# A change to a kernel

A Trainium2 kernel in Tile. Each change is traced through the code before it is run; then its result is given, and at the end why.

## The inputs

From the reference program:

~~~python
kernel_name = 'mk_seq_postln_d1_jaxref_r4_1a40e1'
_drawn_inputs = setup_inputs
def setup_inputs(seed: int=0):
    np.random.seed(seed)
    _w = jnp.asarray
    def _L0_attn_setup():
        import jax, jax.numpy as jnp
        import numpy as np
        import math
        B, N, E, D = (4, 2048, 256, 64)
        key = jax.random.key(seed)
        kx, kq, kk, kv, ko = jax.random.split(key, 5)
        x = jax.random.normal(kx, (B, N, E), dtype=jnp.float32)
        wq = jnp.sign(jax.random.normal(kq, (D, E), dtype=jnp.float32)) / math.sqrt(E)
        wk = jnp.sign(jax.random.normal(kk, (D, E), dtype=jnp.float32)) / math.sqrt(E)
        wv = jnp.sign(jax.random.normal(kv, (D, E), dtype=jnp.float32)) / math.sqrt(E)
        wo = jnp.sign(jax.random.normal(ko, (E, D), dtype=jnp.float32)) / math.sqrt(D)
        return {'x': x, 'wq': wq, 'wk': wk, 'wv': wv, 'wo': wo}
    _L0_attn_in = _L0_attn_setup()
    def _L0_ffn_setup():
        import jax, jax.numpy as jnp
        import numpy as np
        D_IN, D_HID = (256, 1024)
        def _ternary(key, shape):
            return jax.random.randint(key, shape, -1, 2).astype(jnp.float32)
        def _tlin(x, w, s):
            return jnp.einsum('bsi,oi->bso', x, w) * s
        key = jax.random.key(seed)
        ks = jax.random.split(key, 12)
        inv = lambda fan: 1.0 / np.sqrt(fan).astype(np.float32)
        return {'x': jax.random.normal(ks[0], (4, 512, D_IN), dtype=jnp.float32), 'w1_w': _ternary(ks[1], (D_HID, D_IN)), 'w1_s': jax.random.uniform(ks[2], (D_HID,), dtype=jnp.float32) * inv(D_IN), 'w2_w': _ternary(ks[3], (D_HID, D_IN)), 'w2_s': jax.random.uniform(ks[4], (D_HID,), dtype=jnp.float32) * inv(D_IN), 'h1_w': _ternary(ks[5], (D_HID, D_HID)), 'h1_s': jax.random.uniform(ks[6], (D_HID,), dtype=jnp.float32) * inv(D_HID), 'h2_w': _ternary(ks[7], (D_HID, D_HID)), 'h2_s': jax.random.uniform(ks[8], (D_HID,), dtype=jnp.float32) * inv(D_HID), 'w3_w': _ternary(ks[9], (D_IN, D_HID)), 'w3_s': jax.random.uniform(ks[10], (D_IN,), dtype=jnp.float32) * inv(D_HID)}
    _L0_ffn_in = _L0_ffn_setup()
    _d = {'L0_attn_x': _L0_attn_in['x'], 'L0_attn_wq': _L0_attn_in['wq'], 'L0_attn_wk': _L0_attn_in['wk'], 'L0_attn_wv': _L0_attn_in['wv'], 'L0_attn_wo': _L0_attn_in['wo'], 'L0_ffn_w1_w': _L0_ffn_in['w1_w'], 'L0_ffn_w1_s': _L0_ffn_in['w1_s'], 'L0_ffn_w2_w': _L0_ffn_in['w2_w'], 'L0_ffn_w2_s': _L0_ffn_in['w2_s'], 'L0_ffn_h1_w': _L0_ffn_in['h1_w'], 'L0_ffn_h1_s': _L0_ffn_in['h1_s'], 'L0_ffn_h2_w': _L0_ffn_in['h2_w'], 'L0_ffn_h2_s': _L0_ffn_in['h2_s'], 'L0_ffn_w3_w': _L0_ffn_in['w3_w'], 'L0_ffn_w3_s': _L0_ffn_in['w3_s']}
    _x0 = _d['L0_attn_x']
    _d['L0_attn_x'] = jax.random.normal(jax.random.fold_in(jax.random.key(seed), 1), (1, 4096, 256), dtype=_x0.dtype)
    del _x0
    return _d
def setup_inputs(seed=0):
    import zlib
    import numpy as np
    out = dict(_drawn_inputs(seed))
    spreads = {}
    factors = {'L0_ffn_w1_w': 8.0,
     'L0_ffn_w1_s': 8.0,
     'L0_ffn_w2_w': 8.0,
     'L0_ffn_w2_s': 8.0,
     'L0_ffn_h1_w': 8.0,
     'L0_ffn_h1_s': 8.0,
     'L0_ffn_h2_w': 8.0,
     'L0_ffn_h2_s': 8.0,
     'L0_ffn_w3_w': 8.0,
     'L0_ffn_w3_s': 8.0}
    for name, (base, spread) in spreads.items():
        noise = np.random.default_rng([zlib.crc32(name.encode()), seed]).standard_normal(out[name].shape)
        drawn = base * np.exp(spread * noise) if base else spread * noise
        out[name] = jnp.asarray(drawn.astype(out[name].dtype))
    for name, factor in factors.items():
        out[name] = (out[name] * factor).astype(out[name].dtype)
    return out
~~~

## The kernel

This version passes the check below.

~~~python
import functools
import math
from collections import deque
from contextlib import ExitStack
import concourse.bass as bass
import concourse.tile as tile
from concourse import mybir
from concourse.masks import make_identity
from concourse._compat import with_exitstack
F32 = mybir.dt.float32
FR = mybir.dt.float32r
BF = mybir.dt.bfloat16
I32 = mybir.dt.int32
AF = mybir.ActivationFunctionType
ALU = mybir.AluOpType
AX = mybir.AxisListType
PSUM = bass.MemoryType.PSUM
DRAM = bass.MemoryType.DRAM
P = 128
B = 32
NTOK = 4096
E = 256
D = 64
H = 1024
T = 512
NT = NTOK // T
NP = NT // 2
NS = T // P
KE = E // P
KH = H // P
HK = KH // 2
EPS = 1e-5
WARM = 6
CSCALE = math.sqrt(3.0 / D)
SPREAD = 2.0**5
S1, S2, S3, S4, A11, A12, A22 = range(7)
AGAIN = [getattr(mybir.EngineType, e) for e in ("Activation", "PE", "DVE", "SP")]
@with_exitstack
def block_kernel(ctx: ExitStack, tc: tile.TileContext, a: dict, out: bass.AP):
    nc = tc.nc
    cp = ctx.enter_context(tc.tile_pool(name="const", bufs=1))
    def const(name, shape, dt=F32):
        return cp.tile(shape, dt, tag=name, name=name)
    s1 = const("s1", [P, KH])
    s2 = const("s2", [P, KH])
    hs1 = const("hs1", [P, KH])
    hs2 = const("hs2", [P, KH])
    s3 = const("s3", [P, E])
    ident = const("ident", [P, P])
    mhalf = const("mhalf", [P, NS])
    once = const("once", [P, 1])
    ones = const("ones", [P, 1])
    row = const("row", [1, P])
    eps = const("eps", [P, 1])
    inexact = const("inexact", [P, 2])
    m2hi = const("m2hi", [P, E], FR)
    m2lo = const("m2lo", [P, E], FR)
    flag = const("flag", [1, 1], I32)
    def rstd_of(pool, mv, tag, n=NS):
        r = pool.tile([P, NS], F32, tag=f"r{tag}", name=f"r{tag}")
        nc.vector.tensor_scalar(r[:, :n], mv[:, :n, 1], EPS, None, ALU.add)
        nc.gpsimd.tensor_tensor(r[:, :n], r[:, :n], mhalf[:, :n], ALU.pow)
        return r
    fast = ExitStack()
    fast.enter_context(tc.manual_schedule())
    dp = fast.enter_context(tc.tile_pool(name="dram", bufs=1, space=DRAM))
    bp = fast.enter_context(tc.tile_pool(name="banks", bufs=1, space=PSUM))
    wp = fast.enter_context(tc.tile_pool(name="weights", bufs=1))
    p1 = fast.enter_context(tc.tile_pool(name="one", bufs=1))
    p2 = fast.enter_context(tc.tile_pool(name="two", bufs=2))
    p3 = fast.enter_context(tc.tile_pool(name="three", bufs=3))
    bank = [bp.tile([P, T], F32, tag=f"bank{i}", name=f"bank{i}") for i in range(8)]
    al = [bank[i] for i in (6, 7, 4, 5)]
    be = [bank[i] for i in (0, 1, 2, 3)]
    ring = [(bank[4], bank[5]), (bank[0], bank[1]), (bank[2], bank[3])]
    aux = [bank[6], bank[7]]
    def weight(name, shape):
        return wp.tile(shape, FR, tag=name, name=name)
    w1 = weight("w1", [P, KE, H])
    w2 = weight("w2", [P, KE, H])
    w3 = weight("w3", [P, KH, E])
    stacks = weight("stk", [P, NT, T])
    stk = [stacks[:, t, :] for t in range(NT)]
    fb = [wp.tile([P, HK, T], F32, tag=f"f{i}", name=f"f{i}") for i in range(6)]
    ops = [(weight(f"hi{i}", [P, HK, T]), weight(f"lo{i}", [P, HK, T])) for i in range(3)]
    xT = wp.tile([P, 2, KE, T], F32, tag="xT", name="xT")
    sw = [
        dp.tile([7, 2, P, HK, T // 2], F32, tag=f"sw{i}", name=f"sw{i}") for i in range(2)
    ]
    x2 = {}
    def load_x(t, then=lambda d: None):
        x = p2.tile([P, NS, E], F32, tag="x", name=f"x{t}")
        for g in range(NS // 2):
            c = slice(2 * g, 2 * g + 2)
            then(nc.sync.dma_start(out=x[:, c, :], in_=a["x"][t][:, c, :]))
        return x
    def attention_out(t, banks=aux, begun=()):
        ps = []
        for g in range(NS // 2):
            po = banks[g].rearrange("p (j e) -> p j e", j=2)
            for i, m in enumerate((m2hi, m2lo)):
                for j in range(2):
                    q = stk[t][:, (2 * g + j) * P : (2 * g + j + 1) * P]
                    nc.tensor.matmul(
                        po[:, j, :], q, m, start=(i == 0 and j == 0 and g not in begun),
                        stop=(i == 1 and j == 1), skip_group_check=True,
                    )
            ps.append(po)
        return ps
    def norm_stats(us, mv, s0):
        st = p2.tile([P, 2, 6], F32, tag="bn", name="bn")
        for j, u in enumerate(us):
            nc.vector.bn_stats(st[:, j, :], u)
        for j in range(len(us)):
            nc.vector.bn_aggr(mv[:, s0 + j, :], st[:, j, :])
    def attend_norm(t, x, ps, pool, summed=()):
        def total(s):
            return ps[s // 2][:, s % 2, :] if s // 2 in summed else x[:, s, :]
        mv = p2.tile([P, NS, 2], F32, tag="mv1", name=f"mv1_{t}")
        y = pool.tile([P, NS, E], F32, tag=f"x2_{t // 2 % 2}", name=f"x2_{t}", bufs=2)
        r = {}
        x2[t] = y
        def add(g, j=slice(0, 2)):
            u = x[:, 2 * g : 2 * g + 2, :][:, j, :]
            nc.vector.tensor_tensor(u, u, ps[g][:, j, :], ALU.add)
        def stats(g):
            norm_stats([total(2 * g + j) for j in range(2)], mv, 2 * g)
        def root(g):
            r[g] = rstd_of(p2, mv[:, 2 * g : 2 * g + 2, :], "a", 2)
        def norm(s, engine=nc.vector):
            engine.tensor_scalar(
                y[:, s, :], total(s), mv[:, s, 0:1],
                r[s // 2][:, s % 2 : s % 2 + 1], ALU.subtract, ALU.mult,
            )
        def norm_on_act(minus):
            for s in range(NS):
                nc.scalar.activation(
                    y[:, s, :], x[:, s, :], AF.Identity, bias=minus[:, s : s + 1], scale=1.0
                )
                nc.scalar.activation(
                    y[:, s, :], y[:, s, :], AF.Identity, scale=r[s // 2][:, s % 2 : s % 2 + 1]
                )
        def minus_mean():
            m = p2.tile([P, NS], F32, tag="mm", name=f"mm{t}")
            nc.vector.tensor_scalar(m, mv[:, :, 0], -1.0, None, ALU.mult)
            return m
        norm.on_act = norm_on_act, minus_mean
        return add, stats, root, norm
    def turn_on_pe(t, slot):
        hi, lo = slot
        j = t % 2
        def turn(s0, s1):
            for s in range(s0, s1):
                for k in range(KE):
                    nc.tensor.transpose(
                        aux[k][:, s * P : (s + 1) * P], x2[t][:, s, k * P : (k + 1) * P], ident
                    )
        def split(s0, s1):
            c = slice(s0 * P, s1 * P)
            for k in range(KE):
                h = hi[:, 2 * j + k, c]
                nc.scalar.copy(h, aux[k][:, c])
                nc.vector.tensor_tensor(
                    lo[:, 2 * j + k, c], aux[k][:, c], h.bitcast(F32), ALU.subtract
                )
        return turn, split
    moves = deque()
    def move_blocks(t, x):
        n = P // B
        for k in range(KE):
            c = xT[:, t % 2, k, :].rearrange("p (s t) -> p s t", s=NS)
            for i in range(n):
                for q in range(n):
                    moves.append(
                        functools.partial(
                            (nc.sync, nc.gpsimd)[len(moves) % 2].dma_start,
                            out=c[i * B : (i + 1) * B, :, q * B : (q + 1) * B],
                            in_=x[q * B : (q + 1) * B, :, k * P + i * B : k * P + (i + 1) * B],
                        )
                    )
    def move(n):
        for _ in range(min(n, len(moves))):
            moves.popleft()()
    taken = [1]
    def next_slot():
        s = ops[taken[0] % 3]
        taken[0] += 1
        return s
    def convert(src):
        hi, lo = next_slot()
        for h in range(2):
            c = slice(2 * h, 2 * h + 2)
            nc.scalar.copy(hi[:, c, :], src[:, c, :])
            nc.vector.tensor_tensor(
                lo[:, c, :], src[:, c, :], hi[:, c, :].bitcast(F32), ALU.subtract
            )
        return hi, lo
    MOVES = 14
    FILL = {2: 2.0, 3: 4.0, 4: 1.5, 5: 3.5}
    PLACE = {A11: (0, 0), A12: (HK, 0), A22: (HK, T)}
    ORDER = [A11, A12, S2, S1, S3, A22, S4]
    wanted = deque((p, layer, m, h) for p in range(NP) for layer in range(2) for m in ORDER for h in range(2))
    held = deque()
    HELD = 5
    def block(layer, m, h):
        k0, o0 = PLACE[m]
        c = slice(o0 + h * T // 2, o0 + (h + 1) * T // 2)
        return a[f"h{layer + 1}"][:, k0 : k0 + HK, c]
    copies = deque((layer, m, h) for layer in range(2) for m in PLACE for h in range(2))
    products = [0]
    COPY = (1, 2, *range(8, 14), *range(15, 19))
    def copy():
        layer, m, h = copies.popleft()
        nc.sync.dma_start(out=sw[layer][m, h], in_=block(layer, m, h))
    def fetch(most=HELD):
        while wanted and len(held) < most:
            p, layer, m, h = wanted.popleft()
            w = p1.tile([P, HK, T // 2], FR, tag="ws", name=f"ws{m}", bufs=HELD)
            if p == 0 and m in PLACE:
                nc.gpsimd.dma_start(out=w, in_=block(layer, m, h))
            else:
                nc.sync.dma_start(out=w.bitcast(F32), in_=sw[layer][m, h])
            held.append(w)
    def product(ps, part, start):
        for h in range(2):
            w = held.popleft()
            for o in range(2):
                for k in range(HK):
                    for i in range(2):
                        nc.tensor.matmul(
                            ps[2 * h + o], w[:, k, o * P : (o + 1) * P], part[i][:, k, :],
                            start=start and k == 0 and i == 0, stop=k == HK - 1 and i == 1,
                            skip_group_check=True,
                        )
        fetch()
        products[0] += 1
        if products[0] in COPY:
            copy()
        move(MOVES)
    def plus(dst, u, v, op=ALU.add, engine=nc.vector):
        engine.tensor_tensor(dst, u, v, op)
    background = deque()
    owed = [0.0]
    checks_due = [0]
    for_act = deque()
    def fill(us):
        if checks_due[0] > 0:
            checks_due[0] -= 1
            check_job()
            if not isinstance(us, list):
                us -= 1.4
        if isinstance(us, list):
            for _, job in us:
                job()
            return
        owed[0] = min(owed[0] + us, us)
        while background and owed[0] > 0:
            cost, job = background.popleft()
            owed[0] -= cost
            job()
        if not background:
            owed[0] = 0.0
    def square_layer(xb, first, sc, tail, spare, ahead=None):
        ba, bb, bc, bd, b5, b6 = xb
        def gelu(dst, src, o):
            nc.scalar.activation(dst, src, AF.Gelu, scale=sc[:, o : o + 1])
        def both(h):
            c = slice(2 * h, 2 * h + 2)
            plus(ba[:, c], bb[:, c], ba[:, c], ALU.subtract)
            plus(b5[:, c], bd[:, c], ba[:, c], ALU.subtract)
        def c11(o):
            plus(b6[:, o], b6[:, o], be[o])
            gelu(b6[:, o], b6[:, o], o)
        def c22(o):
            plus(bb[:, o], bb[:, o], be[o])
            gelu(bb[:, o], bb[:, o], HK + o)
        def c12(o):
            plus(ba[:, o], ba[:, o], be[o])
            gelu(ba[:, o], ba[:, o], o)
        both(0)
        product(al, first[0], True)
        tail()
        both(1)
        t2 = convert(b5)
        for h in range(2):
            c = slice(2 * h, 2 * h + 2)
            plus(bb[:, c], bd[:, c], bb[:, c], ALU.subtract)
        for o in range(HK):
            nc.scalar.copy(b6[:, o], al[o])
        product(be, first[1], True)
        t1 = convert(ba)
        for h in range(2):
            c = slice(2 * h, 2 * h + 2)
            plus(bc[:, c], bc[:, c], b5[:, c], ALU.subtract)
        for o in range(HK):
            c11(o)
        product(al, t2, False)
        t3 = convert(bb)
        fill(spare[2])
        for o in range(HK):
            nc.scalar.copy(ba[:, o], al[o])
        product(be, t1, True)
        t4 = convert(bc)
        fill(spare[3])
        if for_act:
            for_act.popleft()()
        product(al, t3, False)
        x22 = convert(bd)
        fill(spare[4])
        for o in range(HK):
            nc.scalar.copy(bb[:, o], al[o])
        if for_act:
            for_act.popleft()()
        for o in range(HK):
            c22(o)
        product(al, t4, False)
        n1 = convert(b6)
        fill(spare[5])
        for o in range(HK):
            gelu(b5[:, o], al[o], HK + o)
        product(be, x22, False)
        n2 = convert(b5)
        if ahead:
            ahead(bb)
        for o in range(3):
            c12(o)
        return (b6, ba, b5, bb, bc, bd), (n1, n2), functools.partial(c12, 3)
    att = ExitStack()
    q1 = att.enter_context(tc.tile_pool(name="att1", bufs=1))
    q2 = att.enter_context(tc.tile_pool(name="att2", bufs=2))
    wkv = q1.tile([P, KE, P], F32, tag="wkv", name="wkv")
    wo = q1.tile([P, E], F32, tag="wo", name="wo")
    es = q1.tile([P, 2, D], F32, tag="es", name="es")
    WHOLE = 4
    V = 3 * D
    wvkq = q1.tile([P, KE, V], FR, tag="wvkq", name="wvkq")
    wq1 = q1.tile([P, KE, D], F32, tag="wq1", name="wq1")
    xt = [fb[t // 2][:, 2 * (t % 2) : 2 * (t % 2) + 2, :] for t in range(NT)]
    last = {}
    nc.scalar.dma_start(out=wkv, in_=a["wkv"])
    for k, queue in enumerate((nc.sync, nc.scalar)):
        queue.dma_start(out=xt[0][:, k, :], in_=a["xt"][0][:, k, :])
    for t in range(1, NT):
        last[t] = nc.sync.dma_start(out=xt[t], in_=a["xt"][t])
        if t == WHOLE - 1:
            nc.sync.dma_start(out=wq1, in_=a["wq"][:, :, :D])
    make_identity(nc, ident)
    nc.gpsimd.memset(mhalf, -0.5)
    nc.gpsimd.memset(ones, 1.0)
    nc.gpsimd.memset(row, 1.0)
    nc.gpsimd.memset(eps, EPS)
    nc.scalar.activation(once, mhalf[:, :1], AF.Silu)
    nc.scalar.copy(wvkq[:, :, : 2 * D], wkv)
    def exact(i, src, c):
        nc.vector.scalar_tensor_tensor(
            xT[:, 0, :, c], src, 0.0, wvkq[:, :, c].bitcast(F32),
            ALU.add, ALU.not_equal, accum_out=inexact[:, i : i + 1],
        )
    exact(0, wkv, slice(0, 2 * D))
    nc.vector.tensor_copy(wvkq[:, :, 2 * D :], wq1)
    exact(1, wq1, slice(2 * D, V))
    def raw_blocks(layer, k, raw, queue=nc.sync):
        w = a[f"h{layer + 1}"]
        return [
            queue.dma_start(
                out=raw[:, 2 * j : 2 * j + 2, :].rearrange("p b o -> p (b o)"),
                in_=w[:, k + j * HK, :],
            )
            for j in range(2)
        ]
    def sums(layer, k, raw):
        a11, a21, a12, a22 = (raw[:, i, :].bitcast(F32) for i in range(4))
        if layer == 0 and k < 2:
            so = [
                p1.tile([P, HK, T // 2], FR, tag="ws", name=f"so{layer}", bufs=HELD)
                .rearrange("p k o -> p (k o)").rearrange("p (m o) -> p m o", m=2)
                for _ in range(2)
            ]
        else:
            so = [
                p1.tile([P, 2, T], FR, tag="so", name=f"so{layer}", bufs=2) for _ in range(2)
            ]
        v = [s[:, i, :] for s in so for i in range(2)]
        def store(i):
            nc.gpsimd.dma_start(
                out=sw[layer][2 * i : 2 * i + 2, :, :, k, :].rearrange("m h p o -> p m h o"),
                in_=so[i].bitcast(F32).rearrange("p m (h o) -> p m h o", h=2),
            )
        def first():
            plus(v[0], a21, a22)
            plus(v[1], v[0].bitcast(F32), a11, ALU.subtract)
            store(0)
        def second():
            plus(v[2], a11, a21, ALU.subtract)
            plus(v[3], a12, v[1].bitcast(F32), ALU.subtract)
            store(1)
        return first, second
    xTr = xT.rearrange("p j k t -> p (j k) t")
    raws = fb[4], fb[5], xTr, fb[3]
    xs = {}
    _, last["raw0"] = raw_blocks(0, 0, raws[0])
    xs[0] = load_x(0)
    for name, dst in (("s1", s1), ("s2", s2), ("hs1", hs1), ("hs2", hs2)):
        nc.sync.dma_start(out=dst, in_=a[name])
    def after(d, t):
        tc.add_manual_dep(
            d.ins, last[t].ins.name,
            mybir.DependencyInfo(mybir.DependencyClass.Sync, mybir.DependencyReason.DATA),
            reason="after what is needed first",
        )
    for j in range(2):
        after(nc.gpsimd.dma_start(out=wo[j * D : (j + 1) * D], in_=a["wo"]), 5)
    for c in (slice(0, H // 2), slice(H // 2, H)):
        d = nc.gpsimd.dma_start(out=w1[:, :, c], in_=a["w1"][:, :, c])
        if not c.start:
            after(d, "raw0")
        last.setdefault("w1", d)
        last["w2"] = nc.gpsimd.dma_start(out=w2[:, :, c], in_=a["w2"][:, :, c])
    xs[1] = load_x(1, lambda d: after(d, "w1"))
    raw_blocks(0, 1, raws[1])
    nc.sync.dma_start(out=s3, in_=a["s3"].partition_broadcast(P))
    after(raw_blocks(0, 2, raws[2])[0], "w2")
    turn_of_acc = [3]
    def acc():
        turn_of_acc[0] += 1
        return bank[(turn_of_acc[0] - 1) % 6]
    pw = acc()
    for _ in range(WARM):
        nc.tensor.matmul(
            pw, nc.const_aps.tensor(1.0, [P, P], BF), nc.const_aps.tensor(1.0, [P, T], BF),
            start=True, stop=True,
        )
    pe, pm = bank[4][:, :D], bank[4][:, E:]
    xh, xl, kv, pq = {}, {}, {}, {}
    home = [
        p1.tile([P, 2, T], F32, tag=tag, name=f"kv_{tag}", bufs=bufs)
        for tag, bufs in (("ws", HELD), ("so", 2), ("so", 2))
    ]
    def kv_place(t):
        if t < 2:
            kv[t] = q2.tile([P, NS, P], F32, tag="kv", name=f"kv{t}")
        else:
            kv[t] = home[t // 2 - 1][:, t % 2, :].rearrange("p (s c) -> p s c", s=NS)
    def keys_values(t):
        x = xt[t]
        pk = acc().rearrange("p (s c) -> p s c", s=NS)
        for k in range(KE):
            for s in range(NS):
                nc.tensor.matmul(
                    pk[:, s, :], x[:, k, s * P : (s + 1) * P], wkv[:, k, :],
                    start=(k == 0 and s == 0), stop=(k == KE - 1 and s == NS - 1),
                    skip_group_check=True,
                )
        kv_place(t)
        nc.scalar.copy(kv[t], pk)
    def with_queries(t):
        kv_place(t)
        q = stk[t].rearrange("p (s i d) -> p s i d", s=NS, i=2)
        for g in range(2):
            ps = acc()[:, : 2 * V].rearrange("p (s c) -> p s c", s=2)
            for j in range(2):
                s = 2 * g + j
                for i, part in enumerate((xh[t], xl[t])):
                    for k in range(KE):
                        nc.tensor.matmul(
                            ps[:, j, :], part[:, k, s * P : (s + 1) * P], wvkq[:, k, :],
                            start=(i == 0 and k == 0), stop=(i == 1 and k == KE - 1),
                        )
            c = slice(2 * g, 2 * g + 2)
            nc.scalar.copy(kv[t][:, c, :], ps[:, :, : 2 * D])
            nc.scalar.copy(q[:, c, 0, :], ps[:, :, 2 * D :])
            nc.vector.tensor_tensor(
                q[:, c, 1, :], ps[:, :, 2 * D :], q[:, c, 0, :].bitcast(F32), ALU.subtract
            )
            yield
    def turn_queries(t, ps):
        for s in range(NS):
            c = slice(s * P, (s + 1) * P)
            nc.tensor.transpose(ps[:, c], stk[t][:, c].bitcast(F32), ident)
        pq[t] = ps
    def put_queries(t):
        nc.scalar.copy(stk[t], pq[t])
    places = [
        tuple(x[:, 2 * j : 2 * j + 2, :] for x in pair) for pair in ops for j in range(2)
    ]
    def halves(t):
        xh[t], xl[t] = places[t - WHOLE]
        n = 2 if t in (WHOLE, NT - 1) else 1
        for h in range(n):
            c = slice(h * T // n, (h + 1) * T // n)
            nc.scalar.copy(xh[t][:, :, c], xt[t][:, :, c])
            nc.vector.tensor_tensor(
                xl[t][:, :, c], xt[t][:, :, c], xh[t][:, :, c].bitcast(F32), ALU.subtract
            )
    def energy(t):
        for s in range(NS):
            h = slice(D * (s % 2), D * (s % 2 + 1))
            nc.tensor.matmul(
                pe[h], kv[t][:, s, :D], kv[t][:, s, D:P],
                start=(t == 0 and s < 2), stop=(t == NT - 1 and s >= NS - 2),
            )
    def queries(t, ps):
        pq[t] = ps
        for k in range(KE):
            for j in range(2):
                nc.tensor.matmul(
                    ps[j * D : (j + 1) * D], wq1[:, k, :],
                    xt[t][:, k, j * T // 2 : (j + 1) * T // 2],
                    start=(k == 0), stop=(k == KE - 1),
                )
    def stack(t):
        sides = [slice(j * D, (j + 1) * D) for j in range(2)]
        halves = [stk[t][:, j * T // 2 : (j + 1) * T // 2] for j in range(2)]
        for s, h in zip(sides, halves):
            nc.scalar.copy(h[s], pq[t][s])
        for s, o, h in zip(sides, sides[::-1], halves):
            nc.vector.tensor_tensor(h[o], pq[t][s], h[s].bitcast(F32), ALU.subtract)
    early = [*sums(0, 0, raws[0]), *sums(0, 1, raws[1])]
    for t in range(3):
        keys_values(t)
    halves(4)
    keys_values(3)
    halves(5)
    for t in range(WHOLE, NT):
        for g, _ in enumerate(with_queries(t)):
            if t == WHOLE:
                halves(6 + g)
    queries(0, bank[1][:, :E])
    early[0]()
    stack(0)
    for t in range(NT):
        energy(t)
    nc.scalar.mul(es, pe.unsqueeze(1).to_broadcast([P, 2, D]), CSCALE)
    early[1]()
    first_sum = bank[0].rearrange("p (j e) -> p j e", j=2)
    def with_x(j):
        nc.tensor.matmul(
            first_sum[:, j, :], ident, xs[0][:, j, :], start=(j == 0), stop=False,
            skip_group_check=True,
        )
    with_x(0)
    nc.tensor.matmul(pm, es.rearrange("e c d -> e (c d)"), wo, start=True, stop=True)
    nc.scalar.copy(m2hi, pm)
    nc.vector.tensor_tensor(m2lo, pm, m2hi.bitcast(F32), ALU.subtract)
    with_x(1)
    po = attention_out(0, (bank[0], aux[1]), (0,))
    for t, ps in ((4, bank[5]), (5, bank[2])):
        turn_queries(t, ps)
        put_queries(t)
    queries(1, bank[1][:, E:])
    add, stats, root, norm = attend_norm(0, xs[0], po, p2, (0,))
    stats(0)
    root(0)
    for j in range(2):
        add(1, j)
    norm(0)
    norm(1)
    slot = next_slot()
    turn, split = turn_on_pe(0, slot)
    turn(0, 2)
    stack(1)
    split(0, 2)
    stats(1)
    root(1)
    norm(2)
    norm(3)
    def gate_products(ps, w, o, slot, j, c=slice(0, T)):
        for k in range(KE):
            for i, part in enumerate(slot):
                nc.tensor.matmul(
                    ps[:, c], w[:, k, o * P : (o + 1) * P], part[:, 2 * j + k, c],
                    start=(k == 0 and i == 0), stop=(k == KE - 1 and i == 1),
                )
    def first_products(two, o, slot, c):
        for i, part in enumerate(slot):
            for k in range(KE):
                for ps, w in two:
                    nc.tensor.matmul(
                        ps[:, c], w[:, k, o * P : (o + 1) * P], part[:, k, c],
                        start=(k == 0 and i == 0), stop=(k == KE - 1 and i == 1),
                    )
    def gate(i, xb):
        j, o = divmod(i, KH)
        pa, pb = ring[i % 3]
        g = xb[2 * (o // HK) + j][:, o % HK]
        nc.scalar.activation(g, pa, AF.Silu, scale=s1[:, o : o + 1])
        nc.vector.scalar_tensor_tensor(g, pb, s2[:, o : o + 1], g, ALU.mult, ALU.mult)
    steps = {}
    xb = (fb[0], fb[1], fb[2], fb[3], fb[4], fb[5])
    first_products([*zip(ring[0], (w1, w2))], 0, slot, slice(0, T // 2))
    turn_queries(6, bank[3])
    put_queries(6)
    queries(2, bank[2][:, :E])
    queries(3, bank[2][:, E:])
    turn_queries(7, bank[3])
    put_queries(7)
    turn(2, 4)
    split(2, 4)
    first_products([*zip(ring[1], (w1, w2))], 1, slot, slice(0, T // 2))
    stack(2)
    stack(3)
    for o in range(2):
        for ps, w in zip(ring[o], (w1, w2)):
            gate_products(ps, w, o, slot, 0, slice(T // 2, T))
    att.close()
    late = fast.enter_context(tc.tile_pool(name="late", bufs=2))
    po = attention_out(1)
    add, stats, root, norm = attend_norm(1, xs[1], po, p2)
    raw_blocks(0, 3, raws[3])
    nc.gpsimd.dma_start(out=w3, in_=a["w3"])
    gate(0, xb)
    add(0)
    gate(1, xb)
    add(1)
    turn, split = turn_on_pe(1, slot)
    for i in range(2, 2 * KH):
        for ps, w in zip(ring[i % 3], (w1, w2)):
            gate_products(ps, w, i % KH, slot, i // KH)
        gate(i, xb)
        if i == 2:
            for g in range(2):
                stats(g)
                root(g)
            early[2]()
            early[3]()
        if i == 3:
            for s in range(NS):
                norm(s)
        if i == 5:
            turn(0, 4)
            split(0, 4)
        if i in (11, 14):
            t = 2 + i // 14
            steps[t] = attend_norm(t, xs[t], attention_out(t), late)
            steps[t][0](0)
            steps[t][0](1)
        if i == 4:
            first = [convert(xb[0])]
        if i == 8:
            first.append(convert(xb[2]))
        if i in (6, 7, 9, 10):
            if i in (6, 9):
                later = sums(0, i // 3, raws[i // 3])
            later[i % 3]()
        if i == 7:
            raw_blocks(1, 0, xTr, nc.gpsimd)
            xs[2] = load_x(2)
            xs[3] = load_x(3)
        if i in (4, 14):
            fetch(4 if i == 4 else HELD)
        if i == 14:
            raw_blocks(1, 1, stacks[:, 0:4, :], nc.gpsimd)
    later_raws = xTr, stacks[:, 0:4, :]
    def second_sums(k):
        both = []
        def begin():
            both.extend(sums(1, k, later_raws[k % 2]))
            both[0]()
        def end():
            both[1]()
            if k + 2 < HK:
                raw_blocks(1, k + 2, later_raws[k % 2], nc.gpsimd)
        return [(1.4, begin), (1.4, end)]
    CH = 1024
    checks = [
        (a[n], w, w.shape[1] * w.shape[2]) for n, w in (("w1", w1), ("w2", w2), ("w3", w3))
    ]
    pieces = [
        (src, w, c, min(CH, n - c)) for src, w, n in checks for c in range(0, n, CH)
    ] + [(a[n], None, c, CH) for n in ("h1", "h2") for c in range(0, KH * H, CH)]
    assert all(n <= CH for *_, n in pieces)
    ND = len(pieces) + 4
    differ = p1.tile([P, ND], F32, tag="differ", name="differ")
    mag = p1.tile([P, 2], F32, tag="mag", name="mag")
    mag3 = p1.tile([P, 2, 2], F32, tag="mag3", name="mag3")
    magr = p1.tile([P, 2, 2], FR, tag="magr", name="magr")
    def stage(i):
        src, w, c, n = pieces[i]
        st = p1.tile([P, CH], F32, tag="so", name="stage", bufs=2)
        nc.gpsimd.dma_start(out=st[:, :n], in_=src.rearrange("p k o -> p (k o)")[:, c : c + n])
        return st
    def compare(i, st):
        src, w, c, n = pieces[i]
        if w is not None:
            nc.vector.scalar_tensor_tensor(
                st[:, :n], st[:, :n], 0.0,
                w.rearrange("p k o -> p (k o)")[:, c : c + n].bitcast(F32),
                ALU.add, ALU.not_equal, accum_out=differ[:, i : i + 1],
            )
            return
        layer = int(src is a["h2"])
        m = mag[:, layer : layer + 1]
        if c == 0:
            nc.vector.tensor_reduce(m, st, AX.X, ALU.max, apply_absolute_value=True)
            nc.vector.tensor_scalar(mag3[:, layer, 0:1], m, 1.0, None, ALU.mult)
            nc.vector.tensor_scalar(mag3[:, layer, 1:2], m, 3.0, None, ALU.mult)
            nc.vector.tensor_copy(magr[:, layer, :], mag3[:, layer, :])
            nc.vector.tensor_tensor(
                differ[:, ND - 4 + 2 * layer : ND - 2 + 2 * layer], mag3[:, layer, :],
                magr[:, layer, :].bitcast(F32), ALU.not_equal,
            )
        sg = stacks[:, 0:2, :].rearrange("p t q -> p (t q)")
        nc.scalar.sign(sg, st)
        nc.vector.scalar_tensor_tensor(
            st, sg.bitcast(F32), m, st, ALU.mult, ALU.not_equal, accum_out=differ[:, i : i + 1]
        )
    mvo = p1.tile([P, NT * NS, 2], F32, tag="mvo", name="mvo")
    def last_products(i, part, s):
        ps = (al, be)[i // 2][s]
        k0 = (0, HK, HK, 0)[i]
        for k in range(HK):
            for q in range(2):
                nc.tensor.matmul(
                    ps[:, :E], part[q][:, k, s * P : (s + 1) * P], w3[:, k0 + k, :],
                    start=i % 2 == 0 and k == 0 and q == 0,
                    stop=i % 2 == 1 and k == HK - 1 and q == 1, skip_group_check=True,
                )
    def scaled(t, s):
        ps = (al, be)[t % 2][s]
        d = p2.tile([P, E], F32, tag="d", name=f"d{t}", bufs=4)
        nc.vector.tensor_tensor(d, ps[:, :E], s3, ALU.mult)
        return d
    def take(t, s, engine=nc.gpsimd):
        y = x2[t]
        engine.tensor_tensor(y[:, s, :], y[:, s, :], scaled(t, s), ALU.add)
    def out_norm(t):
        y = x2[t]
        r = {}
        def root(ss):
            norm_stats([y[:, s, :] for s in ss], mvo[:, t * NS : (t + 1) * NS, :], ss[0])
            rs = rstd_of(
                p3, mvo[:, t * NS + ss[0] : t * NS + ss[-1] + 1, :], "o", len(ss)
            )
            r.update({s: rs[:, i : i + 1] for i, s in enumerate(ss)})
        def norm(s, engine=nc.vector):
            engine.tensor_scalar(
                y[:, s, :], y[:, s, :], mvo[:, t * NS + s, 0:1], r[s],
                ALU.subtract, ALU.mult,
            )
        def store(s0, s1, queue=nc.sync):
            queue.dma_start(out=out[t][:, s0:s1, :], in_=y[:, s0:s1, :])
        return root, norm, store
    def end_jobs(t, engine=nc.gpsimd, queue=nc.gpsimd):
        root, norm, store = out_norm(t)
        def half(s):
            root([s, s + 1])
            for i in (s, s + 1):
                norm(i, engine)
            if s:
                store(0, NS, queue)
        return [(1.3, functools.partial(half, s)) for s in (0, 2)]
    def attend_jobs(t, on_act=False):
        add, stats, root, norm = steps[t]
        def half(g):
            stats(g)
            root(g)
            if on_act:
                if g:
                    norms, minus = norm.on_act
                    for_act.append(functools.partial(norms, minus()))
                return
            for s in (2 * g, 2 * g + 1):
                norm(s, nc.gpsimd)
        def turn(s):
            for i in (s, s + 1):
                nc.vector.transpose(xs[t][:, i, :], x2[t][:, i, :])
            if s:
                move_blocks(t, xs[t])
                if on_act:
                    move(len(moves))
        return (
            [(1.3, functools.partial(half, g)) for g in range(2)],
            [(0.8, functools.partial(turn, s)) for s in (0, 2)],
        )
    staged = deque()
    def next_check():
        i = next_check.done
        if len(staged) == 2 or (staged and staged[-1][0] == len(pieces) - 1):
            compare(*staged.popleft())
        if next_check.done < len(pieces):
            staged.append((i, stage(i)))
            next_check.done += 1
    next_check.done = 0
    check_job = next_check
    most = p1.tile([P, 4], F32, tag="most", name="most")
    low, high, fine, some = (most[:, i : i + 1] for i in range(4))
    ok = p1.tile([P, NT * NS], F32, tag="ok", name="ok")
    def bounds(step):
        if step == 0:
            nc.vector.tensor_reduce(some, mvo[:, : (NT - 2) * NS, 1], AX.X, ALU.max)
        if step == 1:
            nc.tensor.transpose(aux[0][:1, :P], some, ident)
            nc.vector.tensor_reduce(most[:1, 3:4], aux[0][:1, :P], AX.X, ALU.max)
        if step == 2:
            nc.tensor.matmul(aux[1][:, :1], row, most[:1, 3:4], start=True, stop=True)
            nc.vector.tensor_scalar(low, aux[1][:, :1], 1.0 / SPREAD, None, ALU.mult)
            nc.vector.tensor_scalar(high, aux[1][:, :1], SPREAD, None, ALU.mult)
        if step == 3:
            assert next_check.done == len(pieces) and not staged
            nc.vector.tensor_reduce(some, differ, AX.X, ALU.add)
            for i in range(2):
                plus(some, some, inexact[:, i : i + 1])
            nc.vector.tensor_scalar(fine, some, 0.0, None, ALU.is_le)
            n = (NT - 2) * NS
            within(ok[:, :n], mvo[:, :n, 1], fine)
    def within(dst, var, so_far):
        nc.vector.tensor_scalar(dst, var, low, so_far, ALU.is_ge, ALU.mult)
        nc.vector.scalar_tensor_tensor(dst, var, high, dst, ALU.is_le, ALU.mult)
    called = [0]
    def ask(n):
        n = min(n, len(pieces) + 2 - called[0])
        checks_due[0] += n
        called[0] += n
    made = {}
    def ahead(src):
        hi, lo = made[2] = stacks[:, :HK, :], stacks[:, HK:, :]
        for h in range(2):
            c = slice(2 * h, 2 * h + 2)
            nc.scalar.copy(hi[:, c, :], src[:, c, :])
            nc.gpsimd.tensor_tensor(
                lo[:, c, :], src[:, c, :], hi[:, c, :].bitcast(F32), ALU.subtract
            )
    for p in range(NP):
        ta, tb = 2 * p, 2 * p + 1
        if p > 0:
            first = []
            ask(1)
            for i in range(2 * KH):
                for ps, w in zip(ring[i % 3], (w1, w2)):
                    gate_products(ps, w, i % KH, slot, i // KH)
                if i == 0:
                    take(tb - 2, 0)
                    take(tb - 2, 1)
                if i == 1:
                    take(tb - 2, 2)
                    take(tb - 2, 3)
                gate(i, xb)
                if i in (2, 3, 5):
                    fill(1.2)
                if i in (4, 8):
                    first.append(convert(xb[0 if i == 4 else 2]))
                if p + 1 < NP and i in (6, 11):
                    t = ta + 2 + int(i == 11)
                    steps[t] = attend_norm(
                        t, xs[t], attention_out(t), (p2, late)[(p + 1) % 2]
                    )
                    steps[t][0](0)
                    steps[t][0](1)
                if i in (9, 10, 12, 13):
                    fill(1.2)
                if p == NP - 1 and i in (11, 13, 15):
                    bounds((i - 11) // 2)
        spare = [FILL, FILL]
        if p + 1 < NP:
            (a0, a1), (a2, a3) = attend_jobs(ta + 2, p == 0)
            (b0, b1), (b2, b3) = attend_jobs(tb + 2, p == 0)
            if p == 0:
                spare = [
                    {2 + k: second_sums(k) for k in range(HK)},
                    {2: [a0, a1], 3: [b0, b1], 4: [a2, a3], 5: [b2, b3]},
                ]
            else:
                background.extend((a0, a1, b0, b1, a2, a3, b2, b3))
        tail = lambda: None
        for layer, sc in enumerate((hs1, hs2)):
            if p + layer > 0:
                ask(4 if p else 1)
            if p == NP - 1 and layer == 1:
                background.append((1.4, functools.partial(bounds, 3)))
            xb, first, tail = square_layer(
                xb, first, sc, tail, spare[layer],
                ahead if p == NP - 1 and layer == 1 else None,
            )
        while background:
            background.popleft()[1]()
        if p == NP - 1:
            break
        for s in range(NS):
            last_products(0, first[0], s)
        move(MOVES)
        tail()
        made[2] = convert(xb[3])
        for s in range(NS):
            last_products(1, first[1], s)
        move(MOVES)
        made[3] = convert(xb[1])
        nc.scalar.activation(once, mhalf[:, :1], AF.Silu)
        for s in range(NS):
            take(ta, s)
        for i in (2, 3):
            for s in range(NS):
                last_products(i, made[i], s)
            if i == 2:
                move(len(moves))
                made[4] = convert(xTr)
        if p + 2 < NP:
            xs[ta + 4] = load_x(ta + 4)
            xs[tb + 4] = load_x(tb + 4)
        slot = made[4]
        xb = (xb[4], xb[5], xb[0], xb[2], xb[3], xb[1])
        background.extend(end_jobs(ta))
        background.extend(end_jobs(tb))
    def minus_mean(t, ss):
        nm = p3.tile([P, 2], F32, tag="minus", name="minus")
        n = t * NS + ss[0]
        nc.vector.tensor_scalar(
            nm[:, : len(ss)], mvo[:, n : n + len(ss), 0], -1.0, None, ALU.mult
        )
        return [nm[:, i : i + 1] for i in range(len(ss))]
    def norm_on_act(t, s, minus, r):
        y = x2[t][:, s, :]
        nc.scalar.activation(y, y, AF.Identity, bias=minus, scale=1.0)
        nc.scalar.activation(y, y, AF.Identity, scale=r)
    def statistics(t, ss):
        norm_stats([x2[t][:, s, :] for s in ss], mvo[:, t * NS : (t + 1) * NS, :], ss[0])
    def roots(t, ss):
        rs = rstd_of(p3, mvo[:, t * NS + ss[0] : t * NS + ss[-1] + 1, :], "o", len(ss))
        return [(m, rs[:, i : i + 1]) for i, m in enumerate(minus_mean(t, ss))]
    def root_on_act(t, s):
        var, r, e = (p3.tile([P, 1], F32, tag=n, name=n) for n in ("var", "rr", "re"))
        mv = mvo[:, t * NS + s, 1:2]
        nc.scalar.activation(r, mv, AF.Sqrt, bias=eps)
        nc.vector.tensor_scalar(var, mv, EPS, None, ALU.add)
        return r, [
            functools.partial(nc.vector.reciprocal, r, r),
            functools.partial(nc.vector.scalar_tensor_tensor, e, r, var, r, ALU.mult, ALU.mult),
            functools.partial(nc.vector.tensor_scalar, e, e, -0.5, 1.5, ALU.mult, ALU.add),
            functools.partial(nc.vector.tensor_tensor, r, r, e, ALU.mult),
        ]
    def store(t, s0, s1):
        nc.sync.dma_start(out=out[t][:, s0:s1, :], in_=x2[t][:, s0:s1, :])
    g, v = nc.gpsimd, nc.vector
    for s in range(NS):
        for i in range(2):
            last_products(i, first[i], s)
    tail()
    take(ta, 0, g)
    take(ta, 1, g)
    made[3] = convert(xb[1])
    nc.scalar.activation(once, ones, AF.Sqrt)
    tc.mark_branch_hint_location("again", "LikelyTaken", engines=AGAIN)
    for s in range(NS):
        for i in (2, 3):
            last_products(i, made[i], s)
    take(ta, 2, g)
    statistics(ta, [0, 1])
    ra = roots(ta, [0, 1])
    for s in range(2):
        norm_on_act(ta, s, *ra[s])
    store(ta, 0, 2)
    take(ta, 3, g)
    statistics(ta, [2])
    take(tb, 0, g)
    statistics(ta, [3])
    ra = roots(ta, [2, 3])
    for s in range(2):
        norm_on_act(ta, 2 + s, *ra[s])
    store(ta, 2, 4)
    d = scaled(tb, 1)
    statistics(tb, [0])
    (r0,) = roots(tb, [0])
    y = x2[tb][:, 1, :]
    nc.vector.tensor_tensor(y, y, d, ALU.add)
    norm_on_act(tb, 0, *r0)
    statistics(tb, [1])
    (r1,) = roots(tb, [1])
    take(tb, 2, v)
    norm_on_act(tb, 1, *r1)
    store(tb, 0, 2)
    n = (NT - 1) * NS
    y, u = x2[tb][:, 2, :], x2[tb][:, 3, :]
    statistics(tb, [2])
    r, steps2 = root_on_act(tb, 2)
    (m,) = minus_mean(tb, [2])
    nc.scalar.activation(y, y, AF.Identity, bias=m, scale=1.0)
    d = scaled(tb, 3)
    steps2[0]()
    v.tensor_tensor(u, u, d, ALU.add)
    steps2[1]()
    st = p2.tile([P, 2, 6], F32, tag="bn", name="bn")
    nc.vector.bn_stats(st[:, 0, :], u)
    steps2[2]()
    steps2[3]()
    nc.vector.bn_aggr(mvo[:, n + 3, :], st[:, 0, :])
    nc.scalar.activation(y, y, AF.Identity, scale=r)
    store(tb, 2, 3)
    r, steps3 = root_on_act(tb, 3)
    within(ok[:, n - NS :], mvo[:, n - NS :, 1], fine)
    steps3[0]()
    nc.vector.tensor_reduce(some, ok, AX.X, ALU.min)
    steps3[1]()
    pf = bank[7][:1, :1]
    nc.tensor.matmul(pf, some, ones, start=True, stop=True)
    steps3[2]()
    steps3[3]()
    nc.vector.tensor_scalar(flag, pf, float(P), None, ALU.is_lt)
    nc.vector.tensor_scalar(u, u, mvo[:, n + 3, 0:1], r, ALU.subtract, ALU.mult)
    store(tb, 3, 4)
    differs = nc.values_load(
        flag, engines=AGAIN, min_val=0, max_val=1,
        skip_runtime_bounds_check_because="0 or 1: a comparison's result",
    )
    fast.close()
    with tc.If(differs > 0, label="again"):
        general(tc, a, out, locals())
def general(tc, a, out, c):
    nc = tc.nc
    with (
        tc.tile_pool(name="gw", bufs=1) as wp,
        tc.tile_pool(name="gp", bufs=2) as p2,
        tc.tile_pool(name="gacc", bufs=5, space=PSUM) as acc,
        tc.tile_pool(name="gpe", bufs=1, space=PSUM) as one,
        tc.tile_pool(name="gaux", bufs=2, space=PSUM) as aux,
    ):
        def weight(name):
            w = wp.tile(list(a[name].shape), F32, tag=f"g{name}", name=f"g{name}")
            nc.sync.dma_start(out=w, in_=a[name])
            return w
        wq, w1, w2, h1, h2, w3 = (weight(n) for n in ("wq", "w1", "w2", "h1", "h2", "w3"))
        wkv, wo = weight("wkv"), weight("wo")
        pe = one.tile([P, D], F32, tag="gpe", name="gpe")
        for t in range(NT):
            xt = p2.tile([P, KE, T], F32, tag="gxt", name="gxt")
            nc.sync.dma_start(out=xt, in_=a["xt"][t])
            for s in range(NS):
                ps = acc.tile([P, T], F32, tag="acc", name="gkv")
                for k in range(KE):
                    nc.tensor.matmul(
                        ps[:, :P], xt[:, k, s * P : (s + 1) * P], wkv[:, k, :],
                        start=(k == 0), stop=(k == KE - 1),
                    )
                kv = p2.tile([P, P], F32, tag="gkv", name="gkv")
                nc.scalar.copy(kv, ps[:, :P])
                nc.tensor.matmul(
                    pe[:D], kv[:, :D], kv[:, D:],
                    start=(t == 0 and s == 0), stop=(t == NT - 1 and s == NS - 1),
                )
        es = wp.tile([D, D], F32, tag="ges", name="ges")
        nc.scalar.mul(es, pe[:D], CSCALE)
        pm = acc.tile([P, T], F32, tag="acc", name="gpm")
        nc.tensor.matmul(pm[:D, :E], es, wo, start=True, stop=True)
        m2 = wp.tile([D, E], F32, tag="gm2", name="gm2")
        nc.scalar.copy(m2, pm[:D, :E])
        def layer_norm(dst, u):
            mv = p2.tile([P, 1, 2], F32, tag="gmv", name="gmv")
            st = p2.tile([P, 6], F32, tag="gbn", name="gbn")
            nc.vector.bn_stats(st, u)
            nc.vector.bn_aggr(mv[:, 0, :], st)
            var = p2.tile([P, 1], F32, tag="gvar", name="gvar")
            r = p2.tile([P, 1], F32, tag="gr", name="gr")
            e = p2.tile([P, 1], F32, tag="ge", name="ge")
            nc.vector.tensor_scalar(var, mv[:, :, 1], EPS, None, ALU.add)
            nc.scalar.activation(r, var, AF.Sqrt)
            nc.vector.reciprocal(r, r)
            nc.vector.tensor_tensor(e, r, r, ALU.mult)
            nc.vector.tensor_tensor(e, e, var, ALU.mult)
            nc.vector.tensor_scalar(e, e, -0.5, 1.5, ALU.mult, ALU.add)
            nc.vector.tensor_tensor(r, r, e, ALU.mult)
            nc.vector.tensor_scalar(
                dst, u, mv[:, 0, 0:1], r[:, 0:1], ALU.subtract, ALU.mult
            )
        def products(w, o, src, nk):
            ps = acc.tile([P, T], F32, tag="acc", name="gps")
            for k in range(nk):
                nc.tensor.matmul(
                    ps, w[:, k, o * P : (o + 1) * P], src[:, k, :],
                    start=(k == 0), stop=(k == nk - 1),
                )
            return ps
        def gelu_layer(src, w, sc):
            h = p2.tile([P, KH, T], F32, tag="gh", name="gh")
            for o in range(KH):
                ps = products(w, o, src, KH)
                nc.scalar.activation(h[:, o, :], ps, AF.Gelu, scale=sc[:, o : o + 1])
            return h
        for t in range(NT):
            xt = p2.tile([P, KE, T], F32, tag="gxt", name="gxt")
            x = p2.tile([P, NS, E], F32, tag="gx", name="gx", bufs=1)
            nc.sync.dma_start(out=xt, in_=a["xt"][t])
            nc.sync.dma_start(out=x, in_=a["x"][t])
            q = p2.tile([D, T], F32, tag="gq", name="gq", bufs=1)
            pq = products(wq, 0, xt, KE)
            nc.scalar.copy(q, pq[:D])
            xT = p2.tile([P, KE, T], F32, tag="gxT", name="gxT", bufs=1)
            for s in range(NS):
                po = aux.tile([P, E], F32, tag="aux", name="gpo")
                nc.tensor.matmul(
                    po, q[:, s * P : (s + 1) * P], m2, start=True, stop=True
                )
                nc.vector.tensor_tensor(x[:, s, :], x[:, s, :], po, ALU.add)
                layer_norm(x[:, s, :], x[:, s, :])
                for k in range(KE):
                    pt = aux.tile([P, P], F32, tag="aux", name="gpt")
                    nc.tensor.transpose(pt, x[:, s, k * P : (k + 1) * P], c["ident"])
                    nc.vector.tensor_copy(xT[:, k, s * P : (s + 1) * P], pt)
            h = p2.tile([P, KH, T], F32, tag="gh", name="gh")
            for o in range(KH):
                pa = products(w1, o, xT, KE)
                pb = products(w2, o, xT, KE)
                g = p2.tile([P, T], F32, tag="gg", name="gg")
                nc.scalar.activation(g, pa, AF.Silu, scale=c["s1"][:, o : o + 1])
                nc.vector.scalar_tensor_tensor(
                    h[:, o, :], pb, c["s2"][:, o : o + 1], g, ALU.mult, ALU.mult
                )
            h = gelu_layer(h, h1, c["hs1"])
            h = gelu_layer(h, h2, c["hs2"])
            y = p2.tile([P, NS, E], F32, tag="gy", name="gy", bufs=1)
            for s in range(NS):
                ps = acc.tile([P, E], F32, tag="acc", name="gpy")
                for k in range(KH):
                    nc.tensor.matmul(
                        ps, h[:, k, s * P : (s + 1) * P], w3[:, k, :],
                        start=(k == 0), stop=(k == KH - 1),
                    )
                nc.vector.tensor_tensor(y[:, s, :], ps, c["s3"], ALU.mult)
                nc.vector.tensor_tensor(y[:, s, :], y[:, s, :], x[:, s, :], ALU.add)
                layer_norm(y[:, s, :], y[:, s, :])
            nc.sync.dma_start(out=out[t], in_=y)
def _chunks(w):
    o, i = w.shape
    return w.T.reshape(i // P, P, o).transpose(1, 0, 2)
def kernel(**inputs):
    import numpy as np
    import concourse.bacc as bacc
    from concourse.bass_utils import run_bass_kernel_spmd
    v = {k.split("_", 1)[1]: np.asarray(x) for k, x in inputs.items()}
    x = v["attn_x"].reshape(NTOK, E)
    wq, wk, wv, wo = (v[f"attn_w{c}"] for c in "qkvo")
    arrays = {
        "x": x.reshape(NT, NS, P, E).transpose(0, 2, 1, 3),
        "xt": x.T.reshape(KE, P, NT, T).transpose(2, 1, 0, 3),
        "wq": _chunks(np.concatenate([wq, wq], axis=0)),
        "wkv": _chunks(np.concatenate([wv, wk], axis=0)),
        "wo": wo.T,
        "w1": _chunks(v["ffn_w1_w"]),
        "w2": _chunks(v["ffn_w2_w"]),
        "h1": _chunks(v["ffn_h1_w"]),
        "h2": _chunks(v["ffn_h2_w"]),
        "w3": _chunks(v["ffn_w3_w"]),
        "s1": v["ffn_w1_s"].reshape(KH, P).T,
        "s2": v["ffn_w2_s"].reshape(KH, P).T,
        "hs1": v["ffn_h1_s"].reshape(KH, P).T,
        "hs2": v["ffn_h2_s"].reshape(KH, P).T,
        "s3": v["ffn_w3_s"],
    }
    nc = bacc.Bacc("TRN2", target_bir_lowering=False, num_devices=1)
    given, args = {}, {}
    for name, arr in arrays.items():
        arr = np.ascontiguousarray(arr)
        given[f"in_{name}"] = arr
        args[name] = nc.dram_tensor(
            f"in_{name}", arr.shape, mybir.dt.from_np(arr.dtype), kind="ExternalInput"
        ).ap()
    out = nc.dram_tensor("out", (NT, P, NS, E), F32, kind="ExternalOutput").ap()
    with tile.TileContext(nc) as tc:
        block_kernel(tc, args, out)
    r = run_bass_kernel_spmd(nc, [given], core_ids=[0])
    got = r.results[0]["out"]
    return got.transpose(0, 2, 1, 3).reshape(1, NTOK, E)
~~~

## The check

Each version is built for the chip and then run in the instruction-level simulator with its race detector on. The run must end, and the outputs must be finite and agree with the reference within bounds. A version can fail by a data race, a semaphore race, a deadlock, NaN or inf, wrong values, a read of memory that it has not written, or a refusal by the build. The simulator fills memory that was never written with NaN and refuses most reads of bytes that still belong to an earlier tile. Tile gives a tile its slot at its first write; tiles of one tag take their slots in the order in which the code first writes them, while other ready work may be reordered; a deadlock over slots is found when the kernel is built. The race detector takes semaphore waits and drains, with what follows from them, as order. Queue order serves between TensorE's matmuls and transposes, except in the row-tile case below; on another engine it does not order a compute instruction's write after an earlier compute instruction's read, whatever the distance. It also counts as data races, when nothing orders them, two engines on one PSUM bank and 32-partition quadrant, reads included; two matmuls from different row tiles of one tiling mode into one bank and quadrant; and two Pool instructions in which different Q7 cores both read or both write the same 16 partitions, the cores being counted from each operand's start partition. A wait on an engine's compute instruction covers its earlier compute instructions. Most reads of SBUF or PSUM bytes last written under another tensor's name are refused, padding included.

## Change 1, to the kernel above

~~~diff
--- before.py
+++ after.py
@@ -416,8 +416,8 @@
             after(d, "raw0")
         last.setdefault("w1", d)
         last["w2"] = nc.gpsimd.dma_start(out=w2[:, :, c], in_=a["w2"][:, :, c])
-    xs[1] = load_x(1, lambda d: after(d, "w1"))
-    raw_blocks(0, 1, raws[1])
+    after(raw_blocks(0, 1, raws[1])[0], "w1")
+    xs[1] = load_x(1)
     nc.sync.dma_start(out=s3, in_=a["s3"].partition_broadcast(P))
     after(raw_blocks(0, 2, raws[2])[0], "w2")
     turn_of_acc = [3]
@@ -622,13 +622,13 @@
                 stats(g)
                 root(g)
             early[2]()
-            early[3]()
         if i == 3:
             for s in range(NS):
                 norm(s)
         if i == 5:
             turn(0, 4)
             split(0, 4)
+            early[3]()
         if i in (11, 14):
             t = 2 + i // 14
             steps[t] = attend_norm(t, xs[t], attention_out(t), late)
~~~

### Trace

1. The hunks, in order:
 - Hunk 1 puts `raw_blocks(0, 1, raws[1])` before `load_x(1)` on the sync queue. The manual edge on `last["w1"]` moves to the first raw DMA. Buffers: fb[5] and the "x" slot of `xs[1]`.
 - Hunk 2 moves `early[3]()` from trip i == 2 to trip i == 5, after `split(0, 4)`. It touches raws[1], the two `so` tiles of layer 0, k = 1 (tag "ws", bufs HELD = 5) and `sw[0]`.

2. Does the moved edge close a cycle? `last.setdefault("w1", d)` holds the first w1 DMA on gpsimd. It waits on `last["raw0"]`, a sync DMA issued before either moved load. Earlier `wo` DMAs wait on `last[5]`, also earlier on sync. No path leads back to the moved loads, so there is no cycle.

3. Are the bytes of hunk 1 free? `xt[t]` uses `fb[t // 2]`, which for t = 0..7 is fb[0] to fb[3]. fb[5] is not among them, and raws[0] is fb[4]. `load_x(1)` takes its default `then`; the tag "x" has two buffers, for xs[0] and xs[1]. Its readers, `add(1, j)`-style calls after `attend_norm(1, xs[1], po, p2)`, still follow the load. This hunk closes.

4. Which call is `early[3]`? `early = [*sums(0, 0, raws[0]), *sums(0, 1, raws[1])]`, so index 3 is `second` for k = 1. It runs `plus(v[2], a11, a21, ...)`, `plus(v[3], a12, v[1].bitcast(F32), ...)` and `store(1)`. With `v = [s[:, i, :] for s in so for i in range(2)]`, v[0] and v[1] lie in so[0], while v[2] and v[3] lie in so[1]. So `second` writes so[1] for the first time and is the last reader of so[0].

5. Is fb[5] overwritten before the later read? Gates write `xb[2 * (o // HK) + j]`, at most xb[3]. fb[5] is b6, first written inside `square_layer`. The read of raws[1] at i == 5 is safe.

6. First writes of tag "ws" before the change:
 - `home[0]` by `kv[2]`; k0a by `early[0]`; k0b by `early[1]`; k1a by `early[2]`; k1b by `early[3]`. That is five tiles in five slots.
 - `fetch(4)` at i == 4 then writes w0..w3, which can take the slots of home, k0a, k0b and k1a. k1a is finished once v[3] and its store are done, both ahead of the fetch in the code.

7. First writes after the change: home, k0a, k0b, k1a, then at i == 4 `if i in (4, 14): fetch(4 ...)` writes w0, w1, w2, w3, and only at i == 5 is k1b written. Slot by slot:
 - w0 takes the untouched fifth slot.
 - w1 takes home's slot, whose last readers are the `energy(2)` and `energy(3)` matmuls.
 - w2 and w3 take the slots of k0a and k0b after their stores.
 - The five slots now hold k1a, w0, w1, w2, w3.

8. Which slot can k1b get?
 - k1a is released only after v[3] is computed, because that instruction reads v[1]. v[3] also writes k1b and follows v[2], whose write needs the slot. That route is circular.
 - w0 to w3 are read by `product`, through `held.popleft()`. The first call is in `square_layer`, after all sixteen gate trips.

9. Could a product run first and free w0? Its `al` banks include bank[4] and bank[5], ring pair 0, used by gates i = 6, 9, 12, 15. Those gates end in `nc.vector.scalar_tensor_tensor`, which the code puts after the blocked v[2] on the same engine. The section stands under `tc.manual_schedule()`, taken from its name to keep the code's order. The Trainium skill states that VectorE's queue is strict FIFO, so the gates cannot overtake v[2]. The product waits on the gates, the gates on v[2], v[2] on a slot, and the slot on the product. Does `fetch(HELD)` at i == 14 help? It only adds a fifth fetched tile behind k1b.

10. Other effects of the delay: `store(1)` for k = 1 still precedes every fetch from `sw[0]`, since the first four fetched tiles are A11 and A12, read by `block(layer, m, h)`. `later` sums at i = 6 use the tag "so". Neither adds a fault.

11. Ranking: hunk 1 is harmless. Hunk 2 turns the first-write order of "ws" into one in which k1b must wait for k1a, which waits for k1b, or for a product behind the blocked VectorE queue. The forecast is a slot deadlock found when the kernel is built. The residual doubt is whether the scheduler could lift the gates over v[2].

Verdict before the run: it deadlocks (chance of passing: 3 in 100).

### Result

The version deadlocked.

~~~text
DeadlockException: Deadlock detected!
Tile so0_189 (needed by I-615, InstTensorTensor from kernel.py::241) is waiting for a slot of tag 'ws' of pool 'one' (bufs=5); all of that tag's slots are held by so0_188, ws4_585, ws4_587, ws5_589, ws5_591.
If the tiles on a line above must be live at the same time, raise bufs= for their tag or give some of them another tag.
  line 1155, in kernel: with tile.TileContext(nc) as tc:
~~~

## Trying a fix

Steps 7 to 9 found this: so0_189 is k1b, wanted by v[2]; so0_188 is k1a; ws4_585, ws4_587, ws5_589 and ws5_591 are w0 to w3 from `fetch(4)`. The delayed `early[3]()` can stay if that fetch moves behind it, to trip 5.

~~~diff
--- before.py
+++ after.py
@@ -647,6 +647,6 @@
             xs[2] = load_x(2)
             xs[3] = load_x(3)
-        if i in (4, 14):
-            fetch(4 if i == 4 else HELD)
+        if i in (5, 14):
+            fetch(4 if i == 5 else HELD)
         if i == 14:
             raw_blocks(1, 1, stacks[:, 0:4, :], nc.gpsimd)
~~~

The `ws` order becomes home, k0a, k0b, k1a, k1b, then w0 to w3. The fifth slot is free for k1b, and the four fetched tiles inherit slots whose users all come earlier. The fifth fetched tile at trip 14 follows k1b's store. Both fetches precede the first product, and no buffer is added. The remaining risk is an unseen ordering fault from the moved DMAs, which looks small. Chance of passing: 94 in 100.

The patched version passed the check.

The run confirms that, in the checker, all of "ws" gets slots once `early[3]()` comes before the fetch; nothing was run on a chip. The patch cures the fault for the check and keeps both hunks. It gives up the earlier issue of four weight loads, now a trip later. A separate tag for the k = 1 pair would take more space; no run tested it. No run tested hunk 1 alone.

## Why change 1 failed

The deciding rule comes from the check's statement: a tile gets its slot at its first write, and tiles of one tag are first written in code order. Before the change, `early[2]()` and `early[3]()` both ran at i == 2, so the k = 1 pair had its slots before `fetch(4 if i == 4 else HELD)` asked for any. The patched version restores that order with both calls still apart.

On a chip. The build stops while the instructions are being ordered, so no program exists and nothing reaches a chip.

The trace in hindsight. The forecast of a slot deadlock was right, and step 7 decided it: its final set is the one that the message lists, and steps 8 and 9 show why none of it is released. Step 9 took the meaning of `tc.manual_schedule()` from its name. Its appeal to VectorE's strict FIFO queue does not close that gap: the deadlock is found while the build is still ordering the instructions, and the queue only keeps an order that the build has already fixed. The result settles the doubt in step 11, since the gates were not lifted over the blocked v[2]. The reordered loads of hunk 1, cleared in steps 2 and 3, also stand in the patched version.

To carry over. When a first write of a tile is moved past another first write in the same tag, list the first writes in code order against bufs, and check that each tile finds a free slot or one whose holder can be released without anything that waits for that tile.
